# A change to a kernel

A Trainium2 kernel in raw Bass. Each change is traced through the code before it is run; then its result is given, and at the end why.

## The inputs

From the reference program:

~~~python
kernel_name = 'mk_early_fusion_d1_tok_img1024_r4_a6e3a4'
~~~

The reference program's inputs, by name, type and shape:

~~~text
x: float32 [32, 3, 96, 96]
txt: float32 [32, 77, 256]
L0_tok_W: float32 [256, 768]
L0_tok_b: float32 [256]
L0_tok_cls_token: float32 [1, 1, 256]
L0_tok_pos_enc: float32 [1, 37, 256]
L0_attn_Wq: float32 [256, 1024]
L0_attn_Wk: float32 [256, 1024]
L0_attn_Wv: float32 [256, 1024]
L0_attn_Wo: float32 [1024, 256]
L0_ffn_router_w: float32 [256, 8]
L0_ffn_router_b: float32 [8]
L0_ffn_w1: float32 [8, 256, 1024]
L0_ffn_b1: float32 [8, 1024]
L0_ffn_w2: float32 [8, 1024, 256]
L0_ffn_b2: float32 [8, 256]
~~~

## The kernel

This version passes the check below. Parts that the changes do not touch are left out, as marked.

~~~python
from contextlib import ExitStack
import concourse.bass as bass
from concourse import mybir
F32 = mybir.dt.float32
F32R = mybir.dt.float32r
BF16 = mybir.dt.bfloat16
I32 = mybir.dt.int32
ALU = mybir.AluOpType
ACT = mybir.ActivationFunctionType
AX = mybir.AxisListType
B, CH, IMG = 32, 3, 96
PX = 16
NPS = IMG // PX
NP = NPS * NPS
TXT = 77
T = 1 + NP + TXT
D = 256
H, DK = 16, 64
HD = H * DK
E, HID = 8, 1024
TOPK = 2
CAP = -(-B * T * 5 // (4 * E))
# ... lines 23 to 26 left out
GB = 4
G = B // GB
GT = GB * T
KC = D // 128
HP = H // 2
PAIRS = HP * GB // 2
PR = CH * PX
HPX = PX // 2
ROW = 272
# ... lines 36 to 44 left out
LAST = G - 1
UNITS = G + 1
ROUTE_PARTS = [(2, 5, 5, 6, 5, 5)] * LAST + [(2, 4, 5, 6, 3, 4), (2, 4, 5, 6, 2, 4)]
CONSTS, SMALL = 9, 32
CLS = NP
PIX_ROWS = 16 * CH * GB // 2
assert CAP == CT * T and GT <= 512 and IMG == NPS * PX
def build(nc, x, txt, tokW, tok_b, cls_token, pos_enc, Wq, Wk, Wv, Wo,
          router_w, router_b, w1, b1, w2, b2, out, slots):
    ctx = ExitStack()
    with ctx:
        def sem(name):
            return ctx.enter_context(nc.semaphore(name))
        base_addr = -(-nc.sbuf_base // 32) * 32
        used = [base_addr]
        def place(name, shape, dt=F32):
            size = 2 if dt == BF16 else 4
            for n in shape[1:]:
                size *= n
            t = nc.alloc_sbuf_tensor_at(name, shape, dt, offset=used[0])
            used[0] += -(-size // 32) * 32
            return t
        ident = place("ident", [128, 128])
        b1T = place("b1T", [128, E * MC])
        stage_a = place("stage_a", [128, 2048])
        x2T_at = used[0] - 4 * 2048
        stage_b = place("stage_b", [128, 2048])
        shared = used[0]
        mask = place("mask", [T, T])
        neg_half = place("neg_half", [T, GB])
        upto = place("upto", [T, T], BF16)
        ones = place("ones", [T, T], BF16)
        router_sb = place("router_sb", [128, KC, E])
        router_bb = place("router_bb", [T, GB, E])
        io8 = place("io8", [T, GB, E])
        wqkv_hi = place("wqkv_hi", [128, KC, 3 * HD], F32R)
        wqkv_lo = place("wqkv_lo", [128, KC, 3 * HD], F32R)
        wo_hi = place("wo_hi", [128, HP, D], F32R)
        wo_lo = place("wo_lo", [128, HP, D], F32R)
# ... lines 84 to 91 stand in the diff
        xT_hi = place("xT_hi", [128, KC, GT], F32R)
        xT_lo = place("xT_lo", [128, KC, GT], F32R)
        qk = place("qk", [128, 2, 2, GT])
        qT, kT = qk[:, 0], qk[:, 1]
        vv = place("vv", [T, GB, HD])
        sm = place("sm", [T, 2, 4, T])
        pr = place("pr", [T, 4, 4, T])
        pT = place("pT", [T, 2, 4, T])
# ... lines 100 to 105 left out
        rows = [place(f"rows{i}", [T, GB, ROW]) for i in range(2)]
# ... lines 107 to 110 left out
        st1 = place("st1", [T, GB, 6])
        mv1 = place("mv1", [T, GB, 2])
        ve1 = place("ve1", [T, GB])
        rstd1 = place("rstd1", [T, GB])
# ... lines 115 to 131 left out
        before = place("before", [T, GB + 1, E], BF16)
# ... lines 133 to 136 left out
        slot = place("slot", [T, TOPK, GB], I32)
        slot_last = place("slot_last", [T, TOPK, GB], I32)
        tokid = place("tokid", [T, GB])
        tokfix = place("tokfix", [T, GB])
        attention_end = used[0]
        used[0] = oT_at
        tok_raw = place("tok_raw", [128, KC, CH * PX * PX])
# ... lines 144 to 151 stand in the diff
        w1_hi = place("w1_hi", [128, KC, HID], F32R)
        w1_lo = place("w1_lo", [128, KC, HID], F32R)
        w2_hi = [place(f"w2_hi{i}", [128, MC, D], F32R) for i in range(2)]
        w2_lo = [place(f"w2_lo{i}", [128, MC, D], F32R) for i in range(2)]
        b2b = place("b2b", [T, E, D])
        hid_hi = place("hid_hi", [128, MC, CAP], F32R)
# ... lines 158 to 169 left out
        bank = [psum(f"bank{i}") for i in range(3)]
        score_bank = [psum(f"score_bank{i}") for i in range(2)]
        pT_bank = psum("pT_bank")
# ... lines 173 to 186 stand in the diff
        scores_done, max_done, bias_done = sem("scores_done"), sem("max_done"), sem("bias_done")
        exp_done, recip_done, normed = sem("exp_done"), sem("recip_done"), sem("normed")
        pT_done, pT_copied = sem("pT_done"), sem("pT_copied")
        o_done, o_hi, o_lo = sem("o_done"), sem("o_hi"), sem("o_lo")
        hx_done, tok_made = sem("hx_done"), sem("tok_made")
        stats1, moments1, vareps1, rstd1_done, xn_done = (sem(n) for n in ("stats1", "moments1", "vareps1", "rstd1_done", "xn_done"))
        stats2, moments2, vareps2, rstd2_done, xn2_done = (sem(n) for n in ("stats2", "moments2", "vareps2", "rstd2_done", "xn2_done"))
        routed, lexp_done = sem("routed"), sem("lexp_done")
        dispatched = sem("dispatched")
        b2_in, meta_done = sem("b2_in"), sem("meta_done")
        slots_in = [[sem(f"slots_in{i}_{part}") for part in range(len(SLOT_PARTS))] for i in range(2)]
        w1_hi_done, w1_lo_done, w2_hi_done, w2_lo_done = (sem(n) for n in ("w1_hi_done", "w1_lo_done", "w2_hi_done", "w2_lo_done"))
# ... lines 199 to 215 left out
        def unit_group(v):
            return min(v, LAST)
        def unit_images(v):
            return range(GB) if v < LAST else range(2 * (v - LAST), 2 * (v - LAST) + 2)
# ... lines 220 to 223 left out
        def routed_after(v, part):
            return sum(sum(p) for p in ROUTE_PARTS[:v]) + sum(ROUTE_PARTS[v][:part + 1])
# ... lines 226 to 245 left out
        def step_jobs(g, n):
# ... lines 247 to 267 left out
                    jobs.append(("C", g - 2, "d"))
            if g == LAST and n - AT_HALF_O in range(2):
                jobs.append(("O", 2 * LAST + n - AT_HALF_O, "d"))
# ... lines 271 to 278 stand in the diff
                JOBS += step_jobs(g_, n_)
        JOBS += [("Y", KC * FIRST_HALF, "a"), ("Y", KC * FIRST_HALF + 1, "d"), ("O", 2 * LAST + 2, "d"), ("L", FIRST_HALF, "d"), ("O", 2 * LAST + 3, "d"),
                 ("Y", KC * SECOND_HALF, "a"), ("Y", KC * SECOND_HALF + 1, "d"), ("C", FIRST_HALF, "d"), ("L", SECOND_HALF, "d"), ("C", SECOND_HALF, "d")]
        JOB_AT = {job[:2]: i for i, job in enumerate(JOBS)}
        def count(jobs, engine=None):
            return sum(1 for j in jobs if engine is None or engine in j[2])
        def job_bank(name, k):
            return bank[JOB_AT[name, k] % len(bank)]
        def job_filled(name, k):
            return JOB_AT[name, k] + 1
        def drained_by(name, k, engine):
            return count(JOBS[:JOB_AT[name, k] + 1], engine)
# ... lines 291 to 293 left out
        def drained(name, k):
            return emptied(JOB_AT[name, k])
# ... lines 296 to 320 left out
        def wait_all(eng, waits):
            for s, v in waits:
                eng.wait_ge(s, v)
# ... lines 324 to 326 left out
            return pe.matmul(out_ap, a[1], b[0], start=False, stop=stop)
        def attention_over(eng):
            eng.wait_ge(dispatched, 16 * TOPK * B)
# ... lines 330 to 343 stand in the diff
                    sp.dma_start(flat[1:2 * PR:2, start:end], flat[0:2 * PR:2, start + HPX:end + HPX]).then_inc(pix_in, 16)
            def load_text(g):
                sp.dma_start(hraw[CLS + 1:T, :, :], txt[bass.ts(g, GB)].rearrange("b t d -> t b d")).then_inc(text_in, 16)
            def set_out(g):
                images = out[bass.ts(g, GT), :].rearrange("(b t) d -> t b d", t=T)
                sp.dma_start(images[1:1 + NP], h2[0:NP, :, :]).then_inc(out_set, 16)
# ... lines 350 to 376 stand in the diff
                    sp.wait_ge(hx_done, 2 * g + 2)
                    load_text(g + 1)
# ... lines 379 to 393 stand in the diff
            def load_w2(e):
                sp.dma_start(stage_b[:, :].rearrange("p (c n) -> p c n", c=MC), w2[bass.ds(e, 1)].rearrange("e (c p) n -> p (e c) n", p=128)).then_inc(w2_in, 16)
            def load_slots(e):
                rows_of = slots[e * CAP:(e + 1) * CAP, :].rearrange("(p t) r -> p t r", p=T)
                for part, (t0, nt) in enumerate(SLOT_PARTS):
                    sp.dma_start(xs[e % 2][:, t0:t0 + nt, :], rows_of[:, t0:t0 + nt, :]).then_inc(slots_in[e % 2][part], 16)
            sp.wait_ge(filled, job_filled("L", SECOND_HALF))
# ... lines 401 to 415 left out
            sp.wait_ge(added, 16 * CT * E)
        @block.gpsimd
        def _(pool):
# ... lines 419 to 442 stand in the diff
            pool.affine_select(out=upto[:, :], in_=upto[:, :], compare_op=ALU.is_ge, fill=0.0, base=0,
                               pattern=[[1, T]], channel_multiplier=-1).then_inc(mask_zero, 1)
            pool.wait_ge(mask_zero, 4)
            pool.memset(mask[:, CLS:CLS + 1], 0.0).then_inc(mask_zero, 1)
            pool.memset(upto[:, CLS:CLS + 1], 0.0).then_inc(mask_zero, 1)
            pool.wait_ge(mask_zero, 6)
            pool.affine_select(out=mask[:, 0:CLS], in_=mask[:, 0:CLS], compare_op=ALU.not_equal, fill=NEG, base=-CLS,
# ... lines 450 to 455 stand in the diff
            pool.wait_ge(tok_made, 3)
            pool.affine_select(out=tokfix[:, :], in_=tokfix[:, :], compare_op=ALU.not_equal, fill=float(-CLS), base=-CLS,
# ... lines 458 to 476 stand in the diff
                      allow_small_or_imprecise_dtypes=True).then_inc(fill_done, 1)
            for N, g, n in steps():
                if 1 <= N <= STEPS:
# ... lines 480 to 484 left out
                if g < G and n in (1, 2):
                    if n == 1:
                        pool.wait_ge(xn_done, GB * (g + 1))
                        if g > 1:
                            wait_all(pool, drained("O", 2 * g - 3))
                    b = slice(2 * n - 2, 2 * n)
                    pool.tensor_tensor(hx[g % 2][:, b, :], hraw[:, b, :], xn[:, b, :], ALU.add).then_inc(hx_done, 1)
# ... lines 492 to 498 stand in the diff
                    rstd(FIRST_HALF, vareps2, rstd2_done, ve2, rstd2, unit_slice(FIRST_HALF))
            for i in range(TOPK * GB):
                if i == TOPK * GB // 2:
                    rstd(SECOND_HALF, vareps2, rstd2_done, ve2, rstd2, unit_slice(SECOND_HALF))
                dispatch(LAST - 1, i)
# ... lines 504 to 507 left out
            def add_results(e):
                for t in range(CT):
                    pool.wait_ge(gated, CT * e + t + 1)
                    pool.indirect_dma_start(out, bass.IndirectOffsetOnAxis(ap=dest[e % 2][:, t:t + 1], axis=0),
                                            yout[:, t, :], None, compute_op=ALU.add).then_inc(added, 16)
            attention_over(pool)
            pool.wait_ge(slots_cleared, 16 * (E + 1))
            for e in range(E):
# ... lines 516 to 527 stand in the diff
            def drain_x(g):
                for k in range(KC):
                    drain("X", KC * g + k, xT_hi[:, k, :], job_bank("X", KC * g + k)[:, 0:GT])
            def drain_k(c):
                drain("K", c, kT[:, c % 2, :], job_bank("K", c)[:, 0:GT])
            def drain_qk(u):
                i, cols = last_cols(u)
                drain("QK", u, qk[:, :, i, cols], job_bank("QK", u)[:, 0:GT].rearrange("p (w t) -> p w t", w=2))
            def drain_v(g, b):
                drain("V", 2 * GB * g + 2 * b, vv[:, b, 0:512], job_bank("V", 2 * GB * g + 2 * b)[0:T, :])
# ... lines 538 to 566 stand in the diff
                act.activation(ex[:, unit_slice(v), :], ls[:, unit_slice(v), :], ACT.Exp).then_inc(lexp_done, 1)
            def take_outputs(m):
                f, c, b = pair_at(m)
# ... lines 570 to 578 stand in the diff
            for N, g, n in steps():
                if g < G:
                    if n == AT_X and g + 1 < G:
                        drain_x(g + 1)
# ... lines 583 to 587 left out
                    if N > 0:
                        for f, b in value_jobs(*divmod(N - 1, PAIRS)):
                            drain_v(f, b)
# ... lines 591 to 663 left out
        def _(dve):
            def split_low(lo, whole, hi, done):
                dve.tensor_tensor(lo, whole, hi.bitcast(F32), ALU.subtract).then_inc(done, 1)
            def drain(name, k, dst, src):
                dve.wait_ge(filled, job_filled(name, k))
                dve.tensor_copy(dst, src).then_inc(dve_drained, 1)
            def drain_x(g):
                for k in range(KC):
                    dve.wait_ge(filled, job_filled("X", KC * g + k))
                    dve.wait_ge(act_drained, drained_by("X", KC * g + k, "a"))
                    split_low(xT_lo[:, k, :], job_bank("X", KC * g + k)[:, 0:GT], xT_hi[:, k, :], dve_drained)
            def drain_q(c):
                drain("Q", c, qT[:, c % 2, :], job_bank("Q", c)[:, 0:GT])
# ... lines 677 to 679 left out
            def drain_v(g, b):
                k = 2 * GB * g + 2 * b + 1
                drain("V", k, vv[:, b, 512:1024], job_bank("V", k)[0:T, :])
# ... lines 683 to 688 left out
            def drain_last_o(b):
                dve.wait_ge(filled, job_filled("O", 2 * LAST + b))
                dve.wait_ge(out_set, 48 * LAST)
                dve.tensor_tensor(h2[:, b, :], job_bank("O", 2 * LAST + b)[0:T, 0:D], hx[LAST % 2][:, b, :], ALU.add).then_inc(dve_drained, 1)
            def drain_y(v):
                tokens = slice(unit_images(v)[0] * T, (unit_images(v)[-1] + 1) * T)
                drain("Y", KC * v + 1, x2T[:, 1, tokens], job_bank("Y", KC * v + 1)[:, tokens])
            def statistics(b, src, st, stats):
                dve.bn_stats(st[:, b, :], src[:, b, :]).then_inc(stats, 1)
            def moments(stats_done, images, st, mv, stats, done):
                dve.wait_ge(stats, stats_done)
                for b in images:
                    i = dve.bn_aggr(mv[:, b, :], st[:, b, :])
                i.then_inc(done, 1)
# ... lines 703 to 743 stand in the diff
            def over_experts(ap):
                return ap[:, :, None].broadcast_to([T, ap.shape[1], E])
            def route(v, part):
                k, im, images = unit_group(v), unit_slice(v), unit_images(v)
                many = len(images)
                at = [routed_after(v, part) - ROUTE_PARTS[v][part]]
                made = [0]
                def step(ins):
                    ins.then_inc(routed, 1)
                    made[0] += 1
                def latest():
                    dve.wait_ge(routed, at[0] + made[0])
# ... lines 756 to 843 left out
            for N, g, n in steps():
# ... lines 845 to 897 left out
                    route(g - 2, ROUTE_NEXT[n])
                if N == STEPS + 2:
                    for b in unit_images(FIRST_HALF):
# ... lines 901 to 915 stand in the diff
            drain_y(FIRST_HALF)
            add_last(2)
            route(FIRST_HALF, 0)
# ... lines 919 to 984 left out
        def _(pe):
            def claim(name, k):
# ... lines 987 to 1007 stand in the diff
                    dst = claim(name, KC * v + k)
                    for b in unit_images(v) if name == "Y" else range(GB):
                        pe.wait_ge(ready, GB * unit_group(v) + b + 1)
# ... lines 1011 to 1020 stand in the diff
                    m = halves(dst, (wqkv_hi[:, k, col:col + 128], wqkv_lo[:, k, col:col + 128]),
                               (xT_hi[:, k, :], xT_lo[:, k, :]), k == 0, k == KC - 1, pe)
                m.then_inc(filled, 1)
            def project_last(u):
                if u == 0:
                    tokens_split(LAST)
                dst = claim("QK", u)
                tokens = slice(u // HP * 2 * T, (u // HP + 1) * 2 * T)
                for w in range(2):
                    col = w * HD + u % HP * 128
                    for k in range(KC):
                        m = halves(dst[:, w * 2 * T:(w + 1) * 2 * T], (wqkv_hi[:, k, col:col + 128], wqkv_lo[:, k, col:col + 128]),
# ... lines 1033 to 1038 stand in the diff
                    m = halves(dst, (xT_hi[:, k, b * T:(b + 1) * T], xT_lo[:, k, b * T:(b + 1) * T]),
                               (wqkv_hi[:, k, col:col + 512], wqkv_lo[:, k, col:col + 512]), k == 0, k == KC - 1, pe)
# ... lines 1041 to 1046 stand in the diff
                        m = halves(dst[0:T, (b % 2) * D:(b % 2 + 1) * D],
                                   (oT_hi[:, c, b * T:(b + 1) * T], oT_lo[:, c, b * T:(b + 1) * T]),
                                   (wo_hi[:, c, :], wo_lo[:, c, :]), c == 0, c == HP - 1, pe)
                m.then_inc(filled, 1)
            def project_last_o(b):
                dst = claim("O", 2 * LAST + b)
                pe.wait_ge(o_lo, PAIRS * LAST + HP * (b // 2 + 1))
# ... lines 1054 to 1056 left out
                m.then_inc(filled, 1)
            def logits(v):
                wait_all(pe, drained("Y", KC * v) + drained("Y", KC * v + 1))
                dst = claim("L", v)
# ... lines 1061 to 1064 left out
            def stay_warm(n):
                for i in range(n):
                    pe.matmul(score_bank[1][:, 0:128], ident[:, :], ident[:, :], start=True, stop=True)
            def count_places(v):
                pe.wait_ge(routed, routed_after(v, 4))
                im = unit_slice(v)
                dst = claim("C", v)[0:T, 0:len(unit_images(v)) * E]
                pe.matmul(dst, upto[:, :], chosen[:, im, :], start=True, stop=False)
                pe.matmul(dst, ones[:, :], before[:, im, :], start=False, stop=True).then_inc(filled, 1)
            def scores(N):
# ... lines 1075 to 1081 left out
                for b in range(2):
                    tokens = slice(o + b * T, o + (b + 1) * T)
# ... lines 1084 to 1106 left out
            pe.wait_ge(ident_done, 1)
            pe.wait_ge(tokW_in, 16)
            for k in range(4):
                dst = claim("W", k)
                for j in (2 * k, 2 * k + 1):
                    for dc in range(KC):
                        src = tok_raw[:, dc, :].rearrange("p (r j) -> p j r", j=HPX)[:, j]
# ... lines 1114 to 1132 stand in the diff
            pe.wait_ge(b1_in, 16)
            dst = claim("B", 0)
# ... lines 1135 to 1141 stand in the diff
                if n % 2 == 0:
                    for m in (N, N + 1):
                        if m < STEPS:
# ... lines 1145 to 1243 left out
    slots = nc.dram_tensor("slots_dram", (E * CAP, ROW), F32).ap()
# ... lines 1245 to 1247 left out
~~~

## The check

Each version is built for the chip and then run in the instruction-level simulator with its race detector on. The run must end, and the outputs must be finite and agree with the reference within bounds. A version can fail by a data race, a semaphore race, a deadlock, NaN or inf, wrong values, a read of memory that it has not written, or a refusal by the build. The simulator fills memory that was never written with NaN and refuses most reads of bytes that still belong to an earlier tile.

## Change 1, to the kernel above

~~~diff
--- before.py
+++ after.py
@@ -84,8 +84,8 @@
         embW = place("embW", [2 * PR, HPX, D])
         pix = place("pix", [2 * PR, GB, NPS, IMG])
         tok = place("tok", [2 * PR, HPX, GB * NP])
-        embT = place("embT", [128, KC, GB * NP])
-        base = place("base", [NP, D])
+        embT = place("embT", [128, KC, GB, NP + 1])
+        base = place("base", [NP + 1, D])
         hraw = place("hraw", [T, GB, D])
         xn = place("xn", [T, GB, D])
         h2 = place("h2", [T, GB, D])
@@ -144,8 +144,7 @@
         b1_raw = place("b1_raw", [E * MC, 128])
         stage_c = place("stage_c", [128, 2048])
         stage_d = place("stage_d", [128, 2048])
-        brow = place("brow", [NP, D])
-        cls_row = place("cls_row", [1, 2, D])
+        brow = place("brow", [NP + 1, D])
         fill = nc.alloc_sbuf_tensor_at("fill", [T, CT, ROW], F32, offset=x2T_at + 4 * 2048)
         assert used[0] <= oT_end and attention_end <= nc.sbuf_usable_end
         used[0] = shared
@@ -173,14 +172,16 @@
         o_bank = [psum(f"o_bank{i}") for i in range(2)]
         ident_zero, ident_done = sem("ident_zero"), sem("ident_done")
         mask_zero, consts_done = sem("mask_zero"), sem("consts_done")
-        fill_done, cls_made, cls_in, base_in = sem("fill_done"), sem("cls_made"), sem("cls_in"), sem("base_in")
+        fill_done, base_made, base_in = sem("fill_done"), sem("base_made"), sem("base_in")
         tokW_in, b1_in, small_in = sem("tokW_in"), sem("b1_in"), sem("small_in")
         wv_in, wq_in, wk_in, wo_in = (sem(f"w{n}_in") for n in ("v", "q", "k", "o"))
         wv_hi, wq_hi, wk_hi, wo_hi_done = (sem(f"w{n}_hi") for n in ("v", "q", "k", "o"))
         wv_lo, wq_lo, wk_lo, wo_lo_done = (sem(f"w{n}_lo") for n in ("v", "q", "k", "o"))
         rows_in = [sem(f"rows_in{i}") for i in range(2)]
-        pix_in, first_in, text_in = sem("pix_in"), sem("first_in"), sem("text_in")
-        packed = sem("packed")
+        pix_in, text_in = sem("pix_in"), sem("text_in")
+        first_in, third_in = [sem(f"first_in{i}") for i in range(2)], sem("third_in")
+        first_text = [sem(f"first_text{i}") for i in range(2)]
+        packed, table_in = sem("packed"), sem("table_in")
         slots_cleared, out_set = sem("slots_cleared"), sem("out_set")
         filled = sem("filled")
         act_drained, dve_drained = sem("act_drained"), sem("dve_drained")
@@ -271,8 +272,9 @@
             if g == LAST and n == PAIRS - 1:
                 jobs.append(("C", LAST - 1, "d"))
             return jobs
-        JOBS = ([("W", k, "d") for k in range(4)] + [("M", 0, "d"), ("E", 0, "d"), ("E", 1, "d"), ("X", 0, "ad"), ("X", 1, "ad")]
-                + [("V", 2 * b, "a") for b in range(GB)] + [("K", 0, "a"), ("Q", 0, "d"), ("K", 1, "a"), ("M", 1, "d"), ("B", 0, "d")])
+        JOBS = ([("W", k, "d") for k in range(4)] + [("M0", 0, "d"), ("E", 0, "d"), ("M0", 1, "d"), ("E", 1, "d"), ("X0", 0, "ad"), ("X0", 1, "ad"),
+                 ("V", 0, "a"), ("X0", 2, "ad"), ("X0", 3, "ad")]
+                + [("V", 2 * b, "a") for b in range(1, GB)] + [("K", 0, "a"), ("Q", 0, "d"), ("K", 1, "a"), ("M", 1, "d"), ("B", 0, "d")])
         PROLOGUE = len(JOBS)
         for g_ in range(G + 1):
             for n_ in range(PAIRS if g_ < G else LAG_O):
@@ -330,14 +332,19 @@
             eng.wait_ge(out_set, 48 * G)
         @block.sync
         def _(sp):
+            def load_first(images):
+                for b in images:
+                    for c in range(CH):
+                        src = x[b, c].rearrange("(n r) w -> r n w", r=PX)
+                        sp.dma_start(pix[2 * PX * c:2 * PX * (c + 1):2, b, :, :], src).then_inc(first_in[b // 2], 16)
             def load_pixels(g):
                 for b in range(GB):
                     for c in range(CH):
                         src = x[GB * g + b, c].rearrange("(n r) w -> r n w", r=PX)
-                        sp.dma_start(pix[2 * PX * c:2 * PX * (c + 1):2, b, :, :], src).then_inc(rows_in[b // 2] if g else first_in, 16)
+                        sp.dma_start(pix[2 * PX * c:2 * PX * (c + 1):2, b, :, :], src).then_inc(rows_in[b // 2], 16)
                 flat = pix[:, :, :, :].rearrange("p b n w -> p (b n w)")
                 half = GB // 2 * NPS * IMG
-                for i in range(2 if g else 0):
+                for i in range(2):
                     sp.wait_ge(rows_in[i], PIX_ROWS * g)
                     end = (i + 1) * half - HPX
                     start = 0 if i == 0 else half - HPX
@@ -350,27 +357,26 @@
                 sp.dma_start(images[0:1], h2[CLS:CLS + 1, :, :]).then_inc(out_set, 16)
                 sp.dma_start(images[1 + NP:T], h2[CLS + 1:T, :, :]).then_inc(out_set, 16)
             sp.dma_start(tok_raw[:, :, :], tokW.rearrange("(c p) f -> p c f", p=128)).then_inc(tokW_in, 16)
-            load_pixels(0)
-            sp.dma_start(cls_row[:, 0, :], cls_token[0]).then_inc(base_in, 16)
-            sp.dma_start(cls_row[:, 1, :], pos_enc[0, 0:1]).then_inc(base_in, 16)
-            sp.dma_start(base[:, :], pos_enc[0, 1:1 + NP, :]).then_inc(base_in, 16)
-            sp.dma_start(brow[:, :], tok_b.rearrange("(o d) -> o d", o=1).broadcast_to([NP, D])).then_inc(base_in, 16)
+            load_first((0, 1))
+            for h in range(2):
+                images = slice(2 * h, 2 * h + 2)
+                sp.dma_start(hraw[CLS + 1:T, images, :], txt[images].rearrange("b t d -> t b d")).then_inc(first_text[h], 16)
+                if h == 0:
+                    load_first((2, 3))
+            sp.dma_start(stage_c[:, :].rearrange("p (c n) -> p c n", c=KC), Wk.rearrange("(c p) n -> p c n", p=128)).then_inc(wk_in, 16)
             sp.dma_start(stage_b[:, :].rearrange("p (c n) -> p c n", c=KC), Wq.rearrange("(c p) n -> p c n", p=128)).then_inc(wq_in, 16)
-            load_text(0)
-            sp.wait_ge(cls_made, 2)
-            sp.dma_start(hraw[CLS:CLS + 1, :, :], cls_row[:, 0:1, :].broadcast_to([1, GB, D])).then_inc(cls_in, 16)
-            sp.dma_start(stage_c[:, :].rearrange("p (c n) -> p c n", c=KC), Wk.rearrange("(c p) n -> p c n", p=128)).then_inc(wk_in, 16)
             sp.dma_start(stage_d[:, :].rearrange("p (c n) -> p c n", c=HP), Wo.rearrange("(c p) n -> p c n", p=128)).then_inc(wo_in, 16)
+            sp.dma_start(b1_raw[:, :], b1.rearrange("e (m p) -> (e m) p", p=128)).then_inc(b1_in, 16)
             sp.dma_start(router_sb[:, :, :], router_w.rearrange("(c p) e -> p c e", p=128)).then_inc(small_in, 16)
             sp.dma_start(router_bb[:, :, :], router_b.rearrange("(o b e) -> o b e", o=1, b=1).broadcast_to([T, GB, E])).then_inc(small_in, 16)
-            sp.wait_ge(packed, 1)
+            sp.wait_ge(packed, 2)
             load_pixels(1)
             def clear_slots():
                 sp.wait_ge(fill_done, 2)
                 for e in range(E):
                     sp.dma_start(slots[e * CAP:(e + 1) * CAP, :].rearrange("(p t) r -> p t r", p=T), fill[:, :, :]).then_inc(slots_cleared, 16)
                 sp.dma_start(out[B * T:B * T + CAP, :].rearrange("(p t) r -> p t r", p=T), fill[:, :, 0:D]).then_inc(slots_cleared, 16)
-            sp.wait_ge(packed, 2)
+            sp.wait_ge(packed, 3)
             load_pixels(2)
             for g in range(G):
                 if g + 1 < G:
@@ -379,15 +385,15 @@
                 if g == 0:
                     clear_slots()
                 elif g + 2 < G:
-                    sp.wait_ge(packed, g + 2)
+                    sp.wait_ge(packed, g + 3)
                     load_pixels(g + 2)
                 if g > 0:
                     wait_all(sp, drained("O", 2 * g - 1))
                     set_out(g - 1)
             wait_all(sp, drained("O", 2 * LAST + GB - 1))
             set_out(LAST)
-            sp.wait_ge(wv_lo, 1)
-            sp.wait_ge(wq_lo, 1)
+            sp.wait_ge(wv_lo, 2)
+            sp.wait_ge(wq_lo, 2)
             sp.wait_ge(slots_cleared, 16 * (E + 1))
             def load_w1(e):
                 sp.dma_start(stage_a[:, :].rearrange("p (c n) -> p c n", c=KC), w1[bass.ds(e, 1)].rearrange("e (c p) n -> p (e c) n", p=128)).then_inc(w1_in, 16)
@@ -419,24 +425,33 @@
             def after(*waits):
                 wait_all(pool, waits)
             pool.memset(ident[:, :], 0.0).then_inc(ident_zero, 1)
-            pool.wait_ge(ident_zero, 1)
+            pool.memset(embT[:, :, :, NP:NP + 1], 0.0).then_inc(ident_zero, 1)
+            pool.wait_ge(ident_zero, 2)
             pool.affine_select(out=ident[:, :], in_=ident[:, :], compare_op=ALU.not_equal, fill=1.0, base=0,
                                pattern=[[-1, 128]], channel_multiplier=1).then_inc(ident_done, 1)
+            pool.dma_start(base[0:NP, :], pos_enc[0, 1:1 + NP, :]).then_inc(base_in, 16)
+            pool.dma_start(base[CLS:CLS + 1, :], pos_enc[0, 0:1]).then_inc(base_in, 16)
+            pool.dma_start(brow[0:NP, :], tok_b.rearrange("(o d) -> o d", o=1).broadcast_to([NP, D])).then_inc(base_in, 16)
+            pool.dma_start(brow[CLS:CLS + 1, :], cls_token[0]).then_inc(base_in, 16)
+            for c in range(CH):
+                src = x[3, c].rearrange("(n r) w -> r n w", r=PX)
+                pool.dma_start(pix[2 * PX * c + 1:2 * PX * (c + 1):2, 3, :, 0:IMG - HPX], src[:, :, HPX:IMG]).then_inc(third_in, 16)
             pool.memset(neg_half[:, :], -0.5).then_inc(consts_done, 1)
+            pool.wait_ge(base_in, 64)
+            pool.tensor_tensor(base[:, :], base[:, :], brow[:, :], ALU.add).then_inc(base_made, 1)
+            pool.wait_ge(consts_done, 1)
+            def rstd(k, vareps, done, ve, out_t, images=slice(0, GB)):
+                pool.wait_ge(vareps, k + 1)
+                pool.tensor_tensor(out_t[:, images], ve[:, images], neg_half[:, images], ALU.pow).then_inc(done, 1)
+            def dispatch(v, i):
+                after((routed, routed_after(v, 5)), (slots_cleared, 16 * (E + 1)))
+                b, j = divmod(i, TOPK)
+                b += unit_images(v)[0]
+                slots_of = slot if v < LAST else slot_last
+                pool.indirect_dma_start(slots, bass.IndirectOffsetOnAxis(ap=slots_of[:, j, b:b + 1], axis=0),
+                                        rows[unit_group(v) % 2][:, b, :], None, bounds_check=E * CAP - 1, oob_is_err=False).then_inc(dispatched, 16)
             pool.memset(mask[:, :], 0.0).then_inc(mask_zero, 1)
             pool.memset(upto[:, :], 1.0).then_inc(mask_zero, 1)
-            pool.wait_ge(base_in, 64)
-            pool.tensor_tensor(base[:, :], base[:, :], brow[:, :], ALU.add).then_inc(cls_made, 1)
-            pool.tensor_tensor(cls_row[:, 0, :], cls_row[:, 0, :], cls_row[:, 1, :], ALU.add).then_inc(cls_made, 1)
-            pool.memset(ones[:, :], 1.0).then_inc(consts_done, 1)
-            for r in rows:
-                pool.memset(r[:, :, :], 0.0).then_inc(consts_done, 1)
-            pool.memset(before[:, 0, :], 0.0).then_inc(consts_done, 1)
-            pool.memset(tokfix[:, :], 1.0).then_inc(tok_made, 1)
-            pool.iota(tokid[:, :], pattern=[[T, GB]], base=0, channel_multiplier=1,
-                      allow_small_or_imprecise_dtypes=True).then_inc(tok_made, 1)
-            pool.iota(io8[:, :, :], pattern=[[0, GB], [1, E]], base=-E, channel_multiplier=0,
-                      allow_small_or_imprecise_dtypes=True).then_inc(consts_done, 1)
             pool.wait_ge(mask_zero, 2)
             pool.affine_select(out=mask[:, :], in_=mask[:, :], compare_op=ALU.is_ge, fill=NEG, base=0,
                                pattern=[[-1, T]], channel_multiplier=1).then_inc(mask_zero, 1)
@@ -450,6 +465,17 @@
                                pattern=[[0, CLS]], channel_multiplier=1).then_inc(consts_done, 1)
             pool.affine_select(out=upto[:, 0:CLS + 1], in_=upto[:, 0:CLS + 1], compare_op=ALU.not_equal, fill=1.0, base=-CLS,
                                pattern=[[0, CLS + 1]], channel_multiplier=1).then_inc(consts_done, 1)
+            rstd(0, vareps1, rstd1_done, ve1, rstd1, slice(0, 2))
+            pool.memset(ones[:, :], 1.0).then_inc(consts_done, 1)
+            for r in rows:
+                pool.memset(r[:, :, :], 0.0).then_inc(consts_done, 1)
+            pool.memset(before[:, 0, :], 0.0).then_inc(consts_done, 1)
+            pool.memset(tokfix[:, :], 1.0).then_inc(tok_made, 1)
+            pool.iota(tokid[:, :], pattern=[[T, GB]], base=0, channel_multiplier=1,
+                      allow_small_or_imprecise_dtypes=True).then_inc(tok_made, 1)
+            pool.iota(io8[:, :, :], pattern=[[0, GB], [1, E]], base=-E, channel_multiplier=0,
+                      allow_small_or_imprecise_dtypes=True).then_inc(consts_done, 1)
+            rstd(1, vareps1, rstd1_done, ve1, rstd1, slice(2, 4))
             pool.wait_ge(tok_made, 2)
             pool.affine_select(out=tokfix[:, :], in_=tokfix[:, :], compare_op=ALU.is_ge, fill=0.0, base=CLS - 1,
                                pattern=[[0, GB]], channel_multiplier=-1).then_inc(tok_made, 1)
@@ -458,19 +484,7 @@
                                pattern=[[0, GB]], channel_multiplier=1).then_inc(tok_made, 1)
             pool.wait_ge(tok_made, 4)
             pool.tensor_tensor(tokid[:, :], tokid[:, :], tokfix[:, :], ALU.add).then_inc(consts_done, 1)
-            def rstd(k, vareps, done, ve, out_t, images=slice(0, GB)):
-                pool.wait_ge(vareps, k + 1)
-                pool.tensor_tensor(out_t[:, images], ve[:, images], neg_half[:, images], ALU.pow).then_inc(done, 1)
-            def dispatch(v, i):
-                after((routed, routed_after(v, 5)), (slots_cleared, 16 * (E + 1)))
-                b, j = divmod(i, TOPK)
-                b += unit_images(v)[0]
-                slots_of = slot if v < LAST else slot_last
-                pool.indirect_dma_start(slots, bass.IndirectOffsetOnAxis(ap=slots_of[:, j, b:b + 1], axis=0),
-                                        rows[unit_group(v) % 2][:, b, :], None, bounds_check=E * CAP - 1, oob_is_err=False).then_inc(dispatched, 16)
-            pool.wait_ge(consts_done, CONSTS)
-            rstd(0, vareps1, rstd1_done, ve1, rstd1)
-            pool.wait_ge(wq_lo, 1)
+            pool.wait_ge(wq_lo, 2)
             pool.memset(fill[:, :, :], 0.0).then_inc(fill_done, 1)
             pool.wait_ge(fill_done, 1)
             pool.iota(fill[:, :, ID:ID + 1], pattern=[[T, CT], [1, 1]], base=B * T, channel_multiplier=1,
@@ -492,7 +506,7 @@
                 if 0 < g < G and n == AT_RSTD2:
                     rstd(g - 1, vareps2, rstd2_done, ve2, rstd2)
                 if g + 1 < G and n == AT_RSTD1:
-                    rstd(g + 1, vareps1, rstd1_done, ve1, rstd1)
+                    rstd(g + 2, vareps1, rstd1_done, ve1, rstd1)
                 if 1 < g < G and n - AT_DISPATCH in range(TOPK * GB):
                     dispatch(g - 2, n - AT_DISPATCH)
                 if N == STEPS:
@@ -516,12 +530,16 @@
                 add_results(e)
         @block.scalar
         def _(act):
-            for b in range(GB):
+            def load_odd(b):
                 for c in range(CH):
                     src = x[b, c].rearrange("(n r) w -> r n w", r=PX)
-                    act.dma_start(pix[2 * PX * c + 1:2 * PX * (c + 1):2, b, :, 0:IMG - HPX], src[:, :, HPX:IMG]).then_inc(first_in, 16)
+                    act.dma_start(pix[2 * PX * c + 1:2 * PX * (c + 1):2, b, :, 0:IMG - HPX], src[:, :, HPX:IMG]).then_inc(first_in[b // 2], 16)
+            load_odd(0)
+            load_odd(1)
             act.dma_start(stage_a[:, :].rearrange("p (c n) -> p c n", c=KC), Wv.rearrange("(c p) n -> p c n", p=128)).then_inc(wv_in, 16)
-            act.dma_start(b1_raw[:, :], b1.rearrange("e (m p) -> (e m) p", p=128)).then_inc(b1_in, 16)
+            act.wait_ge(ident_done, 1)
+            act.activation(pT[0:1, 0, 0, 0:1], ident[0:1, 0:1], ACT.Copy).then_inc(table_in, 1)
+            load_odd(2)
             def drain(name, k, dst, src):
                 act.wait_ge(filled, job_filled(name, k))
                 act.activation(dst, src, ACT.Copy).then_inc(act_drained, 1)
@@ -538,29 +556,44 @@
             def drain_y(v):
                 tokens = slice(unit_images(v)[0] * T, (unit_images(v)[-1] + 1) * T)
                 drain("Y", KC * v, x2T[:, 0, tokens], job_bank("Y", KC * v)[:, tokens])
+            def pack_first(h):
+                act.wait_ge(first_in[h], 16 * CH * (4 - h))
+                if h == 1:
+                    act.wait_ge(third_in, 16 * CH)
+                act.activation(tok[:, :, 2 * h * NP:(2 * h + 2) * NP],
+                               pix[:, 2 * h:2 * h + 2, :, :].rearrange("p b n w -> p (b n w)").rearrange("p (t j) -> p j t", j=PX)[:, 0:HPX, :],
+                               ACT.Copy).then_inc(packed, 1)
             def pack(g):
-                if g == 0:
-                    act.wait_ge(first_in, 32 * CH * GB)
-                else:
-                    act.wait_ge(pix_in, 32 * g)
-                    act.wait_ge(filled, job_filled("M", g - 1))
+                act.wait_ge(pix_in, 32 * g)
+                act.wait_ge(filled, job_filled("M", g - 1) if g > 1 else job_filled("M0", 1))
                 act.activation(tok[:, :, :], pix[:, :, :, :].rearrange("p b n w -> p (b n w)").rearrange("p (t j) -> p j t", j=PX)[:, 0:HPX, :],
                                ACT.Copy).then_inc(packed, 1)
             def split_high(dst, stage, arrived, done):
                 act.wait_ge(arrived, 16)
                 act.activation(dst, stage, ACT.Copy).then_inc(done, 1)
-            pack(0)
-            split_high(wqkv_hi[:, :, 2 * HD:], stage_a[:, :].rearrange("p (c n) -> p c n", c=KC), wv_in, wv_hi)
-            split_high(wqkv_hi[:, :, 0:HD], stage_b[:, :].rearrange("p (c n) -> p c n", c=KC), wq_in, wq_hi)
-            split_high(wqkv_hi[:, :, HD:2 * HD], stage_c[:, :].rearrange("p (c n) -> p c n", c=KC), wk_in, wk_hi)
-            drain_x(0)
-            for b in range(GB):
-                drain_v(0, b)
-                if b == 0:
-                    split_high(wo_hi[:, :, :], stage_d[:, :].rearrange("p (c n) -> p c n", c=HP), wo_in, wo_hi_done)
-                if b == 1:
-                    pack(1)
+            def split_columns(at, half, stage, arrived, done):
+                c = slice(half * 512, half * 512 + 512)
+                split_high(wqkv_hi[:, :, at + half * 512:at + half * 512 + 512], stage[:, :].rearrange("p (c n) -> p c n", c=KC)[:, :, c], arrived, done)
+            def drain_first_x(h):
+                for k in range(KC):
+                    drain("X0", KC * h + k, xT_hi[:, k, 2 * h * T:(2 * h + 2) * T], job_bank("X0", KC * h + k)[:, 0:2 * T])
+            for h in range(2):
+                pack_first(h)
+            split_columns(2 * HD, 0, stage_a, wv_in, wv_hi)
+            split_columns(HD, 0, stage_c, wk_in, wk_hi)
+            drain_first_x(0)
+            split_columns(0, 0, stage_b, wq_in, wq_hi)
+            drain_v(0, 0)
+            drain_first_x(1)
+            split_columns(HD, 1, stage_c, wk_in, wk_hi)
+            drain_v(0, 1)
+            split_columns(2 * HD, 1, stage_a, wv_in, wv_hi)
+            drain_v(0, 2)
+            split_columns(0, 1, stage_b, wq_in, wq_hi)
+            drain_v(0, 3)
+            split_high(wo_hi[:, :, :], stage_d[:, :].rearrange("p (c n) -> p c n", c=HP), wo_in, wo_hi_done)
             drain_k(0)
+            pack(1)
             drain_k(1)
             def router_exp(v):
                 act.wait_ge(routed, routed_after(v, 0))
@@ -570,9 +603,8 @@
                 act.wait_ge(o_done, m + 1)
                 if m == 0:
                     act.wait_ge(filled, PROLOGUE)
-                    act.wait_ge(wk_lo, 1)
+                    act.wait_ge(wk_lo, 2)
                     act.wait_ge(wo_lo_done, 1)
-                    act.wait_ge(cls_in, 16)
                 elif f > 0 and c == 0:
                     act.wait_ge(filled, job_filled("O", 2 * (f - 1) + b // 2))
                 act.activation(oT_hi[:, c, b * T:(b + 2) * T], o_bank[m % 2][:, 0:2 * T], ACT.Copy).then_inc(o_hi, 1)
@@ -703,41 +735,68 @@
             def normalise(b, dst, src, mv, rstd, done):
                 dve.tensor_scalar(dst, src, mv[:, b, 0:1], rstd[:, b:b + 1], ALU.subtract, ALU.mult).then_inc(done, 1)
             def drain_embedded(g):
-                drain("M", g, embT[:, :, :], job_bank("M", g)[:, 0:KC * GB * NP].rearrange("p (k t) -> p k t", k=KC))
+                for k in range(KC):
+                    src = job_bank("M", g)[:, k * GB * NP:(k + 1) * GB * NP].rearrange("p (b n) -> p b n", b=GB)
+                    if k == 0:
+                        dve.wait_ge(filled, job_filled("M", g))
+                    m = dve.tensor_copy(embT[:, k, :, 0:NP], src)
+                m.then_inc(dve_drained, 1)
+            def drain_first_embedded(h):
+                for k in range(KC):
+                    src = job_bank("M0", h)[:, k * 2 * NP:(k + 1) * 2 * NP].rearrange("p (b n) -> p b n", b=2)
+                    if k == 0:
+                        dve.wait_ge(filled, job_filled("M0", h))
+                    m = dve.tensor_copy(embT[:, k, 2 * h:2 * h + 2, 0:NP], src)
+                m.then_inc(dve_drained, 1)
+            def drain_first_x(h):
+                for k in range(KC):
+                    dve.wait_ge(filled, job_filled("X0", KC * h + k))
+                    dve.wait_ge(act_drained, drained_by("X0", KC * h + k, "a"))
+                    tokens = slice(2 * h * T, (2 * h + 2) * T)
+                    split_low(xT_lo[:, k, tokens], job_bank("X0", KC * h + k)[:, 0:2 * T], xT_hi[:, k, tokens], dve_drained)
+            def split_columns(at, half, stage, hi_done, lo_done):
+                c, d = slice(half * 512, half * 512 + 512), slice(at + half * 512, at + half * 512 + 512)
+                dve.wait_ge(hi_done, half + 1)
+                split_low(wqkv_lo[:, :, d], stage[:, :].rearrange("p (c n) -> p c n", c=KC)[:, :, c], wqkv_hi[:, :, d], lo_done)
             def drain_e(g, i):
                 dve.wait_ge(filled, job_filled("E", 2 * g + i))
-                dve.tensor_tensor(hraw[0:NP, 2 * i:2 * i + 2, :], job_bank("E", 2 * g + i)[0:NP, :].rearrange("p (k d) -> p k d", k=2),
-                                  base[:, None, :].broadcast_to([NP, 2, D]), ALU.add).then_inc(dve_drained, 1)
+                dve.tensor_tensor(hraw[0:NP + 1, 2 * i:2 * i + 2, :], job_bank("E", 2 * g + i)[0:NP + 1, :].rearrange("p (k d) -> p k d", k=2),
+                                  base[:, None, :].broadcast_to([NP + 1, 2, D]), ALU.add).then_inc(dve_drained, 1)
             def vareps(k, mv, ve, moments_of, done, images=slice(0, GB)):
                 dve.wait_ge(moments_of, k + 1)
                 dve.tensor_scalar(ve[:, images], mv[:, images, 1], EPS, None, ALU.add).then_inc(done, 1)
             for k in range(4):
                 drain("W", k, embW[:, 2 * k:2 * k + 2, :], job_bank("W", k)[0:2 * PR, :].rearrange("p (j d) -> p j d", j=2))
-            dve.wait_ge(wv_hi, 1)
-            split_low(wqkv_lo[:, :, 2 * HD:], stage_a[:, :].rearrange("p (c n) -> p c n", c=KC), wqkv_hi[:, :, 2 * HD:], wv_lo)
-            drain_embedded(0)
-            dve.wait_ge(cls_made, 2)
-            for i in range(2):
-                drain_e(0, i)
-                if i == 0:
-                    dve.wait_ge(text_in, 16)
-                    dve.wait_ge(cls_in, 16)
-                dve.wait_ge(dve_drained, drained_by("E", i, "d"))
-                for b in (2 * i, 2 * i + 1):
+            def first_statistics(h):
+                drain_e(0, h)
+                dve.wait_ge(first_text[h], 16)
+                dve.wait_ge(dve_drained, drained_by("E", h, "d"))
+                for b in (2 * h, 2 * h + 1):
                     statistics(b, hraw, st1, stats1)
-            moments(GB, range(GB), st1, mv1, stats1, moments1)
-            vareps(0, mv1, ve1, moments1, vareps1)
-            dve.wait_ge(rstd1_done, 1)
-            for b in range(GB):
-                normalise(b, xn[:, b, :], hraw[:, b, :], mv1, rstd1, xn_done)
-            drain_x(0)
-            dve.wait_ge(wk_hi, 1)
-            split_low(wqkv_lo[:, :, HD:2 * HD], stage_c[:, :].rearrange("p (c n) -> p c n", c=KC), wqkv_hi[:, :, HD:2 * HD], wk_lo)
-            dve.wait_ge(wq_hi, 1)
-            split_low(wqkv_lo[:, :, 0:HD], stage_b[:, :].rearrange("p (c n) -> p c n", c=KC), wqkv_hi[:, :, 0:HD], wq_lo)
+                moments(2 * h + 2, range(2 * h, 2 * h + 2), st1, mv1, stats1, moments1)
+                vareps(h, mv1, ve1, moments1, vareps1, slice(2 * h, 2 * h + 2))
+            def first_normalise(h):
+                dve.wait_ge(rstd1_done, h + 1)
+                for b in (2 * h, 2 * h + 1):
+                    normalise(b, xn[:, b, :], hraw[:, b, :], mv1, rstd1, xn_done)
+            drain_first_embedded(0)
+            dve.wait_ge(base_made, 1)
+            first_statistics(0)
+            drain_first_embedded(1)
+            split_columns(2 * HD, 0, stage_a, wv_hi, wv_lo)
+            first_normalise(0)
+            first_statistics(1)
+            drain_first_x(0)
+            split_columns(HD, 0, stage_c, wk_hi, wk_lo)
+            first_normalise(1)
+            drain_first_x(1)
+            split_columns(0, 0, stage_b, wq_hi, wq_lo)
+            split_columns(HD, 1, stage_c, wk_hi, wk_lo)
+            split_columns(2 * HD, 1, stage_a, wv_hi, wv_lo)
+            drain_q(0)
+            split_columns(0, 1, stage_b, wq_hi, wq_lo)
             dve.wait_ge(wo_hi_done, 1)
             split_low(wo_lo[:, :, :], stage_d[:, :].rearrange("p (c n) -> p c n", c=HP), wo_hi[:, :, :], wo_lo_done)
-            drain_q(0)
             drain_embedded(1)
             drain("B", 0, b1T[:, :], job_bank("B", 0)[:, 0:E * MC])
             dve.wait_ge(consts_done, CONSTS)
@@ -901,15 +960,15 @@
                         normalise_rows(FIRST_HALF, b)
                 if g + 1 < G:
                     if n == min(STATS1):
-                        dve.wait_ge(text_in, 16 * (g + 2))
+                        dve.wait_ge(text_in, 16 * (g + 1))
                         dve.wait_ge(dve_drained, drained_by("E", 2 * (g + 1) + 1, "d"))
                     for b in STATS1.get(n, ()):
                         statistics(b, hraw, st1, stats1)
                     if n == MOMENTS1:
                         moments(GB * (g + 2), range(GB), st1, mv1, stats1, moments1)
-                        vareps(g + 1, mv1, ve1, moments1, vareps1)
+                        vareps(g + 2, mv1, ve1, moments1, vareps1)
                     if n in NORM1:
-                        dve.wait_ge(rstd1_done, g + 2)
+                        dve.wait_ge(rstd1_done, g + 3)
                         dve.wait_ge(hx_done, 2 * g + 2)
                     for b in NORM1.get(n, ()):
                         normalise(b, xn[:, b, :], hraw[:, b, :], mv1, rstd1, xn_done)
@@ -987,21 +1046,36 @@
                 wait_all(pe, bank_free(name, k))
                 return job_bank(name, k)
             def embed(g):
-                pe.wait_ge(packed, g + 1)
+                pe.wait_ge(packed, g + 2)
                 dst = claim("M", g)
                 for k in range(KC):
                     for j in range(HPX):
                         m = pe.matmul(dst[:, k * GB * NP:(k + 1) * GB * NP], embW[:, j, k * 128:(k + 1) * 128], tok[:, j, :],
                                       start=(j == 0), stop=(j == HPX - 1))
                 m.then_inc(filled, 1)
-            def transpose_patches(g):
-                wait_all(pe, drained("M", g))
-                for i in range(2):
+            def embed_first(h):
+                pe.wait_ge(packed, h + 1)
+                dst = claim("M0", h)
+                for k in range(KC):
+                    for j in range(HPX):
+                        m = pe.matmul(dst[:, k * 2 * NP:(k + 1) * 2 * NP], embW[:, j, k * 128:(k + 1) * 128], tok[:, j, 2 * h * NP:(2 * h + 2) * NP],
+                                      start=(j == 0), stop=(j == HPX - 1))
+                m.then_inc(filled, 1)
+            def transpose_patches(g, halves_of=range(2)):
+                for i in halves_of:
+                    wait_all(pe, drained("M", g) if g else drained("M0", i))
                     dst = claim("E", 2 * g + i)
                     for b in (2 * i, 2 * i + 1):
                         for k in range(KC):
                             o = b % 2 * D + k * 128
-                            m = pe.transpose(dst[0:NP, o:o + 128], embT[:, k, b * NP:(b + 1) * NP], ident[:, :])
+                            m = pe.transpose(dst[0:NP + 1, o:o + 128], embT[:, k, b, :], ident[:, :])
+                    m.then_inc(filled, 1)
+            def transpose_first_tokens(h):
+                for k in range(KC):
+                    dst = claim("X0", KC * h + k)
+                    for i in range(2):
+                        pe.wait_ge(xn_done, 2 * h + i + 1)
+                        m = pe.transpose(dst[:, i * T:(i + 1) * T], xn[:, 2 * h + i, k * 128:(k + 1) * 128], ident[0:T, 0:T])
                     m.then_inc(filled, 1)
             def transpose_tokens(name, v, src, ready):
                 for k in range(KC):
@@ -1011,10 +1085,12 @@
                         m = pe.transpose(dst[:, b * T:(b + 1) * T], src[:, b, k * 128:(k + 1) * 128], ident[0:T, 0:T])
                     m.then_inc(filled, 1)
             def tokens_split(g):
-                wait_all(pe, drained("X", KC * g + KC - 1))
+                wait_all(pe, drained("X", KC * g + KC - 1) if g else drained("X0", 2 * KC - 1))
             def project(name, c):
                 if c % HP == 0:
                     tokens_split(c // HP)
+                if c < HP:
+                    pe.wait_ge({"K": wk_lo, "Q": wq_lo}[name], 1 + c // (HP // 2))
                 dst = claim(name, c)[:, 0:GT]
                 col = (0 if name == "Q" else HD) + c % HP * 128
                 for k in range(KC):
@@ -1033,6 +1109,9 @@
                                    (xT_hi[:, k, tokens], xT_lo[:, k, tokens]), k == 0, k == KC - 1, pe)
                 m.then_inc(filled, 1)
             def project_v(g, b, half):
+                if g == 0:
+                    wait_all(pe, drained("X0", KC * (b // 2) + KC - 1))
+                    pe.wait_ge(wv_lo, 1 + half)
                 dst = claim("V", 2 * GB * g + 2 * b + half)[0:T, :]
                 col = 2 * HD + half * 512
                 for k in range(KC):
@@ -1041,6 +1120,8 @@
                 m.then_inc(filled, 1)
             def project_o(g, i):
                 dst = claim("O", 2 * g + i)
+                if g == 0:
+                    pe.wait_ge(wo_lo_done, 1)
                 pe.wait_ge(o_lo, PAIRS * g + PAIRS - 1 + i)
                 for b in (2 * i, 2 * i + 1):
                     for c in range(HP):
@@ -1114,19 +1195,17 @@
                         o = (j % 2) * D + dc * 128
                         m = pe.transpose(dst[0:2 * PR, o:o + 128], src, ident[:, :])
                 m.then_inc(filled, 1)
-            stay_warm(16)
             wait_all(pe, drained("W", 3))
-            embed(0)
-            transpose_patches(0)
-            stay_warm(16)
-            transpose_tokens("X", 0, xn, xn_done)
-            tokens_split(0)
-            pe.wait_ge(wv_lo, 1)
-            for b in range(GB):
+            for h in range(2):
+                embed_first(h)
+                transpose_patches(0, (h,))
+            stay_warm(6)
+            transpose_first_tokens(0)
+            project_v(0, 0, 0)
+            transpose_first_tokens(1)
+            for b in range(1, GB):
                 project_v(0, b, 0)
-            pe.wait_ge(wk_lo, 1)
             project("K", 0)
-            pe.wait_ge(wq_lo, 1)
             project("Q", 0)
             project("K", 1)
             embed(1)
@@ -1135,7 +1214,6 @@
             pe.transpose(dst[:, 0:E * MC], b1_raw[:, :], ident[0:E * MC, 0:E * MC]).then_inc(filled, 1)
             pe.wait_ge(consts_done, CONSTS)
             pe.wait_ge(small_in, SMALL)
-            pe.wait_ge(wo_lo_done, 1)
             for N, g, n in steps():
                 if n == AT_X and g + 1 < G:
                     transpose_tokens("X", g + 1, xn, xn_done)
~~~

### Trace

1. The hunks in order.
 - `embT` gets NP+1 columns per image, `base` and `brow` get row 36, and `cls_row` goes.
 - Semaphores: `base_made`, `first_in[2]`, `third_in`, `first_text[2]` and `table_in` come; `cls_made` and `cls_in` go.
 - JOBS: M 0 becomes M0 0..1, and X 0..1 becomes X0 0..3, with V 0 between the X0 pairs.
 - SP: first pixels and text load in halves; `packed` thresholds rise by one; `wv_lo` and `wq_lo` waits become 2.
 - GpSimd: base loads, image 3's odd rows, split rstd, reordered constants.
 - ScalarE: `load_odd`, a dummy activation on `pT`, `pack_first`, half-column weight splits.
 - VectorE: per-half embedding, statistics, normalise and splits; the `moments1` and `rstd1_done` thresholds rise by one.
 - TensorE: half embeds, half transposes; weight waits move into the projections.

2. Sizes: NP = 36, T = 114, GB = 4, KC = 2. `embT` grows from 288 to 296 floats, 32 bytes per partition. `base` and `brow` grow only in partitions. The prologue overlay loses `cls_row`, 2048 bytes. Growth is negligible.

3. Who writes the class row? `embT[:, :, :, NP:NP + 1]` is zeroed by GpSimd under `ident_zero`. `pool.wait_ge(ident_zero, 2)` precedes the `affine_select` that raises `ident_done`, and TensorE begins with `pe.wait_ge(ident_done, 1)`. The drains write only `0:NP`, so the zero column persists. The transpose into `dst[0:NP + 1, ...]` gives zero in row 36, and `drain_e` adds `base[36]` = pos_enc[0, 0] + cls_token. Rows 0..35 get pos_enc plus tok_b, as before. All four base DMAs total 64, `base_in` is waited for at 64, and VectorE waits on `base_made`. The value equals the former `cls_row` sum.

4. Does rewriting row 36 for every group disturb anything? The text DMA starts at partition 37, so it is disjoint. The hx reads of `hraw` already had to precede rows 0..35 being rewritten by the same `drain_e` instruction; row 36 rides on that ordering.

5. Pixel counts. `first_in[0]`: SP 2×3 DMAs and ScalarE 2×3, 12×16 = 192; the wait is 16·3·4 = 192. `first_in[1]`: SP 6, ScalarE 3 (image 2), 9×16 = 144; the wait is 16·3·3 = 144. `third_in`: 48 against 48. Each is the full total, as the Trainium skill's DMA page demands: only the full 16 per transfer shows that data landed. Odd rows lack their last 8 columns, but the pack reads j = 0..7 of each 16, so columns 88..95 are unread.

6. Later groups: `rows_in[i]` gets 6×16 = 96 per group from g = 1, and PIX_ROWS·g = 96. `load_pixels(1)` waits for packed 2, after both halves were read. `pack(1)` raises packed to 3; `load_pixels(2)` and `embed(1)` want 3. `pack(1)` overwrites `tok` only after `job_filled("M0", 1)`. The remaining `g + 3` and `g + 2` agree.

7. Job order. Indices: W 0–3, M0 0 at 4, E 0 at 5, M0 1 at 6, E 1 at 7, X0 at 8 and 9, V 0 at 10, X0 at 11 and 12, V 2, 4, 6 at 13–15, K 0 at 16, Q 0 at 17, K 1 at 18, M 1 at 19, B at 20. TensorE issues exactly so. ScalarE drains X0 0, 1, V 0, X0 2, 3, V 2, 4, 6, K 0, K 1: the "a" order. VectorE drains W, M0 0, E 0, M0 1, E 1, X0 0..3, Q 0, M 1, B: the "d" order. Each embedding drain copies twice but increments once, on the last, matching one count per job.

8. Is there a cycle? ScalarE splits V half 0 and K half 0 before the first X0 drain, and VectorE's waits for `wv_hi` and `wk_hi` at 1 come at or before that use. `first_normalise(0)` needs GpSimd's `rstd(0)`, which needs vareps of half 0, already issued. V 0 needs X0 1 and `wv_lo` 1. VectorE's `split_columns(0, 0)` needs ScalarE's Q half 0, issued after X0 0, 1. VectorE's V half 1 split needs ScalarE past V 2, whose projection needs only X0 and `wv_lo` 1. `drain_q(0)` needs V 4 and V 6 drained and `wq_lo` 1; all come earlier. `wq_hi` 2 follows V 4, and Wo follows V 6. `pack(1)` needs only SP's pixels, and K 1's bank needs V 6. No loop appears.

9. Weight halves: `project` waits for 1 + c // 4, so c = 0..3 use columns 0..511 and c = 4..7 the rest. `project_v` waits for 1 + half. Both steps match the split columns. `project_o` for g = 0 takes over the `wo_lo_done` wait.

10. Statistics counters. `moments1` after halves: 1, 2; group 1: 3. `vareps(g + 2)` at g = 0 waits for 3, `rstd(2)` for `vareps1` 3, and NORM1 for `rstd1_done` 3. `stats1` is 4 after group 0 and GB·2 = 8 for group 1. `text_in` counts from group 1, so 16·(g + 1) is right.

11. Constants: neg_half 1, mask and upto 2, ones 1, rows 2, before 1, io8 1, tokid 1: 9 = CONSTS. Does dropping GpSimd's wait for CONSTS expose `neg_half`? `pool.wait_ge(consts_done, 1)` runs when only the neg_half memset can have raised it. GpSimd's `dispatch` reads rows after `routed`, and VectorE waited for CONSTS first.

12. Overlays. `fill` starts where `stage_b` does: 8192 bytes beyond `stage_a`. GpSimd waits for `wq_lo` 2, so both halves have been read. SP reuses the stages after `wv_lo` and `wq_lo` 2. `oT_hi` overlays `stage_c`, `stage_d`, `brow` and `b1_raw`; m = 0 waits for PROLOGUE, `wk_lo` 2 and `wo_lo_done`. `brow` is covered through `base_made`, VectorE, then TensorE's fills.

13. PSUM: the second k of M0 starts a group in the same bank after the first k is complete, so clearing bits there harms nothing (the Trainium skill's PSUM page: `first_mm` clears bits, not data). VectorE's X0 read waits for `drained_by(..., "a")`, so the two readers never meet in a bank. `stay_warm(6)` uses `score_bank[1]`, untouched in the prologue.

14. The dummy activation writes `pT[0:1, 0, 0, 0:1]` after `ident_done`. `pT` lies before the overlay; its real writes come after many ScalarE increments that other engines wait on, and ScalarE in turn waits for those engines' later increments (`filled`, `pT_done`). `table_in` has no waiter, which is harmless.

15. Left-out lines, such as `emptied` and the steady-state waits on X jobs, cannot be checked for a surviving ("X", 0) lookup. Nothing printed does one. The riskiest new access is the class row read through `embT`'s padding column, closed by `ident_zero` 2 before `ident_done`. The forecast is a pass.

Verdict before the run: it passes the check (chance of passing: 80 in 100).

### Result

The version passed the check. It also gave the right result on a Trainium2 chip.

## Why change 1 passed

A near version failed with a semaphore race:

~~~text
SemaphoreRace: DVE (I-3897) waits for semaphore $125 text_in >= 16, which can be met by SP (I-156) (incremented it to 16) and also by SP (I-163) (incremented it to 32): on hardware the wait may pass after either.
~~~

From that version to this one:

~~~diff
--- before.py
+++ after.py
@@ -181,4 +181,5 @@
         pix_in, text_in = sem("pix_in"), sem("text_in")
         first_in, third_in = [sem(f"first_in{i}") for i in range(2)], sem("third_in")
+        first_text = [sem(f"first_text{i}") for i in range(2)]
         packed, table_in = sem("packed"), sem("table_in")
         slots_cleared, out_set = sem("slots_cleared"), sem("out_set")
@@ -360,5 +361,5 @@
             for h in range(2):
                 images = slice(2 * h, 2 * h + 2)
-                sp.dma_start(hraw[CLS + 1:T, images, :], txt[images].rearrange("b t d -> t b d")).then_inc(text_in, 16)
+                sp.dma_start(hraw[CLS + 1:T, images, :], txt[images].rearrange("b t d -> t b d")).then_inc(first_text[h], 16)
                 if h == 0:
                     load_first((2, 3))
@@ -769,5 +770,5 @@
             def first_statistics(h):
                 drain_e(0, h)
-                dve.wait_ge(text_in, 16 * (h + 1))
+                dve.wait_ge(first_text[h], 16)
                 dve.wait_ge(dve_drained, drained_by("E", h, "d"))
                 for b in (2 * h, 2 * h + 1):
@@ -960,5 +961,5 @@
                 if g + 1 < G:
                     if n == min(STATS1):
-                        dve.wait_ge(text_in, 16 * (g + 3))
+                        dve.wait_ge(text_in, 16 * (g + 1))
                         dve.wait_ge(dve_drained, drained_by("E", 2 * (g + 1) + 1, "d"))
                     for b in STATS1.get(n, ()):
~~~

The place that could most easily break is the first text load. It is now two DMAs from SP, one per pair of images, issued with no wait for the first to land before the second. In the near version both incremented `text_in`, and VectorE waited with `text_in, 16 * (h + 1)`. Its message says that the wait for `text_in >= 16` can be met by SP I-156 (to 16) and also by SP I-163 (to 32). Those are the two halves: the six DMAs of `load_first((2, 3))` stand between them, which accounts for the numbers 157 to 162, and the later `load_text` calls come after both.

The rule behind the message: between DMAs that share a semaphore, an increment that a wait does not count must be ordered after that wait or after the increments that it counts. The Trainium skill's DMA page gives the chip's reason: up to 16 engines finish independently, so a second in-flight DMA's increments can fill the first one's count.

Here `then_inc(first_text[h], 16)` pairs with `dve.wait_ge(first_text[h], 16)`, one semaphore per half. `text_in` then counts only later groups, hence `16 * (g + 1)`. Each later `load_text(g + 1)` is issued behind `sp.wait_ge(hx_done, 2 * g + 2)`. That orders it after the previous group's text: `hx` follows `xn_done`, and those normalisations follow VectorE's wait for that text (`first_text[h]` for group 0, `text_in` for the later groups).

Of the other semaphores that several prologue DMAs share, `first_in[h]`, `third_in` and `base_in` are waited for only at their full totals: 192 or 144, 48, and 64.

The trace in hindsight. The forecast was right, but no step decided the riskiest place. Step 1 lists `first_text[2]`, and step 10 checks only that "`text_in` counts from group 1"; the wait on `first_text[h]` is never tested. Step 5's full-total argument covers the pixel loads only.

Step 8 has several false clauses. "`pack(1)` needs only SP's pixels": it also waits for `job_filled("M0", 1)`, which is 7, as step 6 says. "`drain_q(0)` needs V 4 and V 6 drained": Q 0 is job 17 and shares its bank with job 14, V 4; V 6 is job 15 and shares with K 1. V 2's projection "needs only X0 and `wv_lo` 1": V 2 is job 13 and shares its bank with job 10, V 0, which must be drained too. VectorE's `wk_hi` wait does not come "at or before" the first X0 drain: `split_columns(HD, 0, stage_c, wk_hi, wk_lo)` stands after `drain_first_x(0)`. None of these makes a cycle.

Step 4 leans on existing ordering, and step 12's `oT_hi` layout on left-out lines. As indexed, over 8 head pairs and 456 tokens of at most 4 bytes, `oT_hi` takes at most 14592 bytes per partition, less than the 16384 of `stage_c` and `stage_d`, which lie between `b1_raw` and `brow`; so it cannot overlay all four by itself. The pass settles step 15's doubt over a stale ("X", 0) lookup.

To carry over. When one DMA load is split into several in flight together, check that each part awaited separately has its own semaphore, or that the only wait is for the full total. Then recount the later waits on the old semaphore.
